# A change to a kernel

A Trainium2 kernel in Tile. Each change is traced through the code before it is run; then its result is given, and at the end why.

## The inputs

The reference program's inputs, by name, type and shape:

~~~text
L0_attn_a_x: float32 [4, 512, 128]
L0_attn_a_W: float32 [400, 128]
L0_attn_b_Wi: float32 [128, 128]
L0_attn_b_Wf: float32 [128, 128]
L0_attn_b_Wg: float32 [128, 128]
L0_attn_b_conv_i: float32 [128, 4]
L0_attn_b_conv_f: float32 [128, 4]
L0_attn_b_g_norm_weight: float32 [128]
L0_attn_b_Wo: float32 [128, 128]
L0_ffn_gate_w: float32 [8, 128]
L0_ffn_expert_bias: float32 [8]
L0_ffn_w1: float32 [8, 128, 352]
L0_ffn_w2: float32 [8, 352, 128]
L0_ffn_w3: float32 [8, 128, 352]
~~~

## The kernel

This version passes the check below. Parts that the changes do not touch are left out, as marked.

~~~python
from contextlib import ExitStack
import concourse.bass as bass
import concourse.tile as tile
from concourse import mybir
from concourse.masks import make_identity
from concourse._compat import with_exitstack
FP = mybir.dt.float32
BF = mybir.dt.bfloat16
I32 = mybir.dt.int32
AF = mybir.ActivationFunctionType
ALU = mybir.AluOpType
AX = mybir.AxisListType
PSUM = bass.MemoryType.PSUM
P = 128
# ... lines 15 to 21 left out
class Val:
    def __init__(self, kind, tile=None):
        self.kind, self.t = kind, tile
        self.users, self.end, self.slot = 0, 0.0, None
        self.parts = {}
class Op:
    def __init__(self, engs, fn, vals, pri, late, size, table):
        self.engs, self.fn, self.vals, self.pri, self.late = engs, fn, vals, pri, late
        self.size, self.table = size, table
        self.preds, self.succs, self.waits = set(), [], 0
        self.ready, self.fin, self.eng = 0.0, 0.0, None
class Plan:
# ... lines 34 to 37 left out
        self.pairs = [[0.0, 0.0, t] for t in pairs]
        self.ops = []
        self.table = "ln"
        self.sent = 0
        self.log, self.fills = [], []
    def op(self, engs, fn, r=(), w=(), pri=0.0, late=None, after=(), hold=(), size=0.0,
           table=None):
        vals = list(hold)
        for v in hold:
            v.users += 1
        o = Op(dict(engs), fn, vals, pri, late, size, table)
        o.preds.update(after)
        for how, items in ((0, r), (1, w)):
            for it in items:
                v, part = it if isinstance(it, tuple) else (it, None)
                if v not in vals:
                    vals.append(v)
                    v.users += 1
                hit = v.parts if part is None else [p for p in (part, None) if p in v.parts]
                for p in hit:
                    o.preds.update(v.parts[p][0])
                    if how:
                        o.preds.update(v.parts[p][1])
        for how, items in ((0, r), (1, w)):
            for it in items:
                v, part = it if isinstance(it, tuple) else (it, None)
                if how:
                    if part is None:
                        v.parts = {}
                    v.parts[part] = ([o], [])
                else:
                    if part is None and v.parts:
                        for p in v.parts:
                            v.parts[p][1].append(o)
                    else:
                        v.parts.setdefault(part, ([], []))[1].append(o)
        o.preds.discard(o)
        self.ops.append(o)
        return o
    def room(self, v):
        if v.kind == "b1":
            got = [
                (max(p[h], 0.0), p[1 - h] is not None, i, h)
                for i, p in enumerate(self.pairs) for h in range(2) if p[h] is not None
            ]
        elif v.kind == "b2":
            got = [
                (max(p[0], p[1]), False, i, 0)
                for i, p in enumerate(self.pairs) if p[0] is not None and p[1] is not None
            ]
        else:
            got = [(s[0], False, i, 0) for i, s in enumerate(self.free[v.kind]) if s[0] is not None]
        return got
# ... lines 91 to 93 left out
    def take(self, v, t):
        at, _, _, i, h = self.pick(v, t)
# ... lines 96 to 113 left out
    def run(self):
# ... lines 115 to 118 left out
        ready = sorted((o for o in self.ops if not o.waits), key=lambda o: o.pri)
# ... lines 120 to 141 left out
            o.fn({"PE": self.nc.tensor, "DVE": self.nc.vector, "ACT": self.nc.scalar,
                  "POOL": self.nc.gpsimd, "SP": self.nc.sync}[e])
# ... lines 144 to 160 left out
    def lull(self, t0, t1):
        n = int(((t1 - t0) * self.PART - 0.1) / self.FILL)
        free = [(p[h], i, h) for i, p in enumerate(self.pairs) for h in range(2)
                if p[h] is not None and p[h] <= t0 + 0.1]
        if t1 - t0 < self.LULL or n < 1 or t0 < 2.5 or not free:
            return
        _, i, h = min(free)
        for _ in range(n):
            self.nc.tensor.matmul(self.pairs[i][2][:, h, 0 : self.idle.shape[1]], self.idle, self.idle,
                                  start=True, stop=True)
        self.pairs[i][h] = t0 + n * self.FILL
        self.fills.append((t0, t1, n))
    def choose(self, ready, clock, keep):
        now = min(clock.values())
        kept = set()
        cand = {e: [] for e in clock}
        for o in ready:
            at = o.ready
            need = [v for v in o.vals if v.kind and v.slot is None]
            ok = True
            if need:
                groups = {"ps" if v.kind in ("b1", "b2") else v.kind for v in need}
                if groups & kept:
                    continue
# ... lines 185 to 199 stand in the diff
            cand[e].append((max(clock[e], at), o))
        best = None
        for e, cs in cand.items():
            if not cs:
                continue
            first = min(s for s, _ in cs)
            for s, o in cs:
                if s <= first + 0.15:
                    if best is None or s < best[0]:
# ... lines 209 to 232 left out
):
    nc = tc.nc
    B, T, C = x.shape
    NB = T // P
    NH = W.shape[0] - 3 * C
    HS = C // NH
    HV = HS + 1
    NG = NH // 4
    NE, _, HID = w1.shape
# ... lines 242 to 245 left out
    HT = B // 2 * NB
    ALL = (2 * HT * P + NE * (P - 1)) // P
    NS = min(most, ALL)
    tagn = "all" if over is None else ""
# ... lines 250 to 254 left out
    assert T == 4 * P and C == P and HS == 8 and NH == 16
    const = ctx.enter_context(tc.tile_pool(name="const", bufs=1))
    psum = ctx.enter_context(tc.tile_pool(name="psum", bufs=1, space=PSUM))
    def tile_of(shape, nm, dt=FP):
        return const.tile(shape, dt, tag=nm, name=nm)
    def many(nm, n, shape, dt=FP):
        return [tile_of(shape, f"{nm}{k}", dt) for k in range(n)]
    banks = psum.tile([P, 8, T], FP, tag="ps", name="ps")
# ... lines 263 to 277 stand in the diff
            "G3": many("G3_", 2, [P, 3, NB * NH], BF),
            "GT": many("GT_", 2, [NB * NH, 3, P], BF),
            "st": many("st", 6, [P, NB, 10]),
            "yb": many("yb", 3, [P, 2, NB * 4 * 2 * HV]),
            "xb": many("xb", 4, [P, GR, RW]),
            "y": many("y", 10, [P, C]),
            **{f"xk{k}": xkt[k : k + 1] for k in range(4)},
            "sm": many("sm", 28, [P, (NB + 1) * NE]),
            "big": many("big", 1, [P, NS * NE]),
            "of": many("of", 2, [P, NS], I32),
            "sl": many("slt", 4, [P, 2 * NB], I32),
            "h2": many("h2_", 6, [P, 2, NB * NE]),
            "hot": many("hot", 2, [P, NB + 1, NE], BF),
        },
        pairs_ps,
    )
    plan.nc = nc
    op = plan.op
    def fixed(shape, nm, dt=FP):
        return Val(None, tile_of(shape, nm, dt))
# ... lines 298 to 306 stand in the diff
        return {"DVE": ve(n, True), "ACT": act(n)}
    def flex(n):
        return {"DVE": ve(n) + 0.1, "POOL": pool(n)}
    def pe(n, passes=2):
        return passes * (0.03 + n * 0.0008)
    def pb(n):
        return 0.03 + n * 0.0006
    def copy(e, dst, src):
        if e is nc.scalar:
            e.copy(dst, src)
        else:
            e.tensor_copy(dst, src)
    def fours(t):
        return t.rearrange("p (n c) -> p n c", n=NB)
    xs = [fixed([P, NB, C], f"x{b}") for b in range(B)]
    wnat = new("k2")
    wT = fixed([P, 4, P], "wT")
    wfk = fixed([P, CK, C], "wfk")
    gnat = fixed([NE, C], "gnat")
    gT = fixed([P, NE], "gT")
    bias8 = fixed([P, NE], "bias8")
    we = fixed([P, NE, WE], "we")
    hw = fixed([P, 4, C], "hw")
    cw = fixed([P, 2, CK], "cw")
    gn = fixed([P, 1], "gn")
    gn2 = fixed([P, 1], "gn2")
    zero = fixed([P, RW], "zero")
# ... lines 334 to 345 stand in the diff
    def sp(fn, r=(), w=(), pri=0.0, late=2.2, after=(), cost=0.5, size=0.1, q="SP"):
        return op({q: cost}, fn, r, w, pri, late, after, size=size)
    PRE, LATER, INIT = -5000.0, -4000.0, -2500.0
    sp(lambda e: e.dma_start(out=xs[0].t, in_=x[0].rearrange("(n p) c -> p n c", p=P)),
       w=[xs[0]], pri=PRE, size=1.3)
    sp(lambda e: (
        e.dma_start(out=fours(wnat.t)[:, 0:3, :], in_=W[0 : 3 * C, :].rearrange("(k p) c -> p k c", p=P)),
        e.dma_start(out=fours(wnat.t)[:NH, 3, :], in_=W[3 * C : 3 * C + NH, :]),
# ... lines 354 to 357 left out
    def pl(fn, r=(), w=(), pri=PRE, n=128):
        return op({"POOL": pool(n)}, fn, r, w, pri)
# ... lines 360 to 362 left out
        base=0, channel_multiplier=-1), r=[ones], w=[upto], pri=PRE + 2)
    pl(lambda e: e.affine_select(
        out=after_.t, in_=ones.t, pattern=[[-1, P]], compare_op=ALU.is_gt, fill=0.0,
        base=0, channel_multiplier=1), r=[ones], w=[after_], pri=PRE + 3)
    op({"DVE": 0.2}, lambda e: e.memset(mhalf.t, -0.5), w=[mhalf], pri=PRE - 1)
# ... lines 368 to 375 stand in the diff
       r=[ident], w=[hsel], pri=INIT)
    for k, t in enumerate(padt):
        pl(lambda e, t=t: e.memset(t[:, 0:PAD], 0.0), w=[slots_v[6 + k]], n=32, pri=-600.0)
    for k, t in enumerate(xkt):
        pl(lambda e, t=t, k=k: e.iota(
            t[:, :, C : C + 1].rearrange("p n o -> p (n o)").bitcast(I32), pattern=[[P, NB]],
            base=k % 2 * HT * P + k // 2 * T, channel_multiplier=1), w=[slots_v[10 + k]], n=32, pri=-600.0)
# ... lines 383 to 388 left out
    op({"DVE": ve(P)}, lambda e: e.tensor_tensor(upto_b.t, upto.t, ident.t, ALU.subtract),
# ... lines 390 to 394 left out
    pl(lambda e: e.iota(eidx.t, pattern=[[1, NE]], base=-NE, channel_multiplier=0,
                        allow_small_or_imprecise_dtypes=True), w=[eidx], n=32, pri=-600.0)
    def initial(mark):
        for k, t in enumerate(vt):
# ... lines 399 to 404 stand in the diff
        for k, t in enumerate(gst):
            for u in range(2):
                op({"DVE": 1.76}, lambda e, t=t, u=u: e.memset(t[:, u], 1.0 - 2.0 * u),
                   w=[(slots_v[4 + k], u)], pri=INIT + 2 + u + 20 * k, after=mark)
    warm = new("b1")
    for k in range(14):
        op({"PE": 0.45}, lambda e: e.matmul(
            warm.t[:, 0:P], ones.t, ones.t, start=True, stop=True), r=[ones], w=[warm], pri=INIT)
    pw = new("b1")
    op({"PE": 0.8}, lambda e: [
        e.transpose(fours(pw.t)[:, k, :], fours(wnat.t)[:, k, :], ident.t) for k in range(3)
    ] + [e.transpose(fours(pw.t)[:, 3, :NH], fours(wnat.t)[:NH, 3, :], ident.t[:NH, :NH])],
       r=[wnat, ident], w=[pw], pri=PRE)
    op({"ACT": act(400)}, lambda e: (
        e.copy(wT.t[:, 0:3, :], fours(pw.t)[:, 0:3, :]), e.copy(wT.t[:, 3, :NH], fours(pw.t)[:, 3, :NH])
    ), r=[pw], w=[wT], pri=PRE)
    def later(mark):
        a = [mark]
# ... lines 423 to 425 left out
        ), w=[gnat, bias8], pri=LATER, after=a, cost=1.0)
# ... lines 427 to 460 left out
        op({"DVE": 0.2}, lambda e: e.tensor_copy(gT.t, pw2.t[:, 0:NE]), r=[pw2], w=[gT], pri=LATER)
        op({"DVE": 0.2}, lambda e: e.tensor_scalar(gn2.t, gn.t, -0.5, None, ALU.mult),
           r=[gn], w=[gn2], pri=LATER)
        dg = new("k2")
        op({"POOL": pool(T)}, lambda e: e.tensor_tensor(
            dg.t.rearrange("p (k c) -> p k c", k=CK),
            ident.t.unsqueeze(1).to_broadcast([P, CK, C]),
            cw.t[:, 1, :].unsqueeze(2).to_broadcast([P, CK, C]), ALU.mult),
           r=[ident, cw], w=[dg], pri=-600.0)
# ... lines 470 to 472 left out
        op({"DVE": ve(T, True)}, lambda e: e.tensor_tensor(
            wfk.t, pc.t.rearrange("p (k c) -> p k c", k=CK),
            hw.t[:, 1, :].unsqueeze(1).to_broadcast([P, CK, C]), ALU.mult),
           r=[pc, hw], w=[wfk], pri=-600.0)
    def normed(b, dst, part, pri, start=()):
        st = new("st")
        xb = xs[b]
        for n in range(NB):
            op({"DVE": 0.21}, lambda e, n=n: e.bn_stats(st.t[:, n, 0:6], xb.t[:, n, :]),
               r=[xb], w=[(st, n)], pri=pri, after=start)
        op({"DVE": 0.3}, lambda e: [e.bn_aggr(st.t[:, n, 6:8], st.t[:, n, 0:6]) for n in range(NB)],
           r=[st], w=[st], pri=pri)
        op({"POOL": 1.4}, lambda e: (
            e.tensor_scalar(st.t[:, :, 8], st.t[:, :, 7], LN_EPS, None, ALU.add),
            e.tensor_tensor(st.t[:, :, 9], st.t[:, :, 8], mhalf.t[:, 0:1].to_broadcast([P, NB]), ALU.pow),
        ), r=[st, mhalf], w=[st], pri=pri)
        op({"DVE": 0.2}, lambda e: e.scalar_tensor_tensor(
            st.t[:, :, 8], st.t[:, :, 6], -1.0, st.t[:, :, 9], ALU.mult, ALU.mult), r=[st], w=[(st, "b")], pri=pri)
        last = None
        for n in range(NB):
            to = lambda n=n: dst.t[:, part * T + n * P : part * T + (n + 1) * P]
            last = op({"DVE": 0.32, "ACT": 0.4}, lambda e, n=n, to=to: (
                e.activation(to(), xb.t[:, n, :], AF.Identity, scale=st.t[:, n, 9:10], bias=st.t[:, n, 8:9])
                if e is nc.scalar else
                e.tensor_scalar(to(), xb.t[:, n, :], st.t[:, n, 9:10], st.t[:, n, 8:9], ALU.mult, ALU.add)),
               r=[st, xb], w=[(dst, part * NB + n)], pri=pri)
# ... lines 499 to 505 stand in the diff
        ], r=[(src, part * NB + n) for n in range(NB)] + [ident], w=[ps], pri=pri, hold=[dst])
        op(either(T), lambda e: copy(e, dst.t[:, at : at + T], ps.t), r=[ps], w=[(dst, part)], pri=pri)
    pairs = [(i, j) for j in range(NB - 1) for i in range(j + 1, NB)]
    NF = NB - 1
    n0, n1, n2 = NB * NH, NF * NH, (NF - 1) * NH
    made = {}
    lns, exps, tanhs, silus = [], [], [], []
    done = {}
    def gates(b, pri):
        for n in (4 * (b - 2) + 3,):
            start = [done[n]] if n in done else []
        xn, xnT = new("k2"), new("k2")
        made_norm = normed(b, xn, 0, pri, start)
        if b == 0:
# ... lines 520 to 526 stand in the diff
        pr = new("b2")
        wg = wT.t.rearrange("p k c -> p (k c)")[:, 2 * P : 3 * P + NH]
        p4 = lambda: pr.t.rearrange("p k (u c) -> p (k u) c", u=2)
        op({"PE": 1.05}, lambda e: [
            e.matmul(p4()[:, n, 0 : P + NH], xnT.t[:, n * P : (n + 1) * P], wg, start=True, stop=True)
            for n in range(NB)
        ], r=[wT, xnT], w=[pr], pri=pri, hold=[lq, v])
        op(either(T), lambda e: copy(e, qT.t, pp.t[:, 0, :]), r=[pp], w=[qT], pri=pri)
        op(either(T), lambda e: copy(e, kf.t, pp.t[:, 1, :]), r=[pp], w=[kf], pri=pri)
        r4 = lambda: p4()[:, :, P : P + NH]
        lo = lambda: lq.t[:, 0, :].rearrange("p (n h) -> p n h", n=NB)
        ng = lambda: lq.t[:, 1, :].rearrange("p (n h) -> p n h", n=NB)
        op({"DVE": 0.45}, lambda e: (
            e.tensor_scalar(lo(), r4(), 0.0, None, ALU.min),
            e.scalar_tensor_tensor(ng(), lo(), 2.0, r4(), ALU.mult, ALU.subtract),
        ), r=[pr], w=[lq], pri=pri)
        lns.append(op({"ACT": 0.6}, lambda e: (
            e.activation(lq.t[:, 1, :], lq.t[:, 1, :], AF.Exp),
            e.activation(lq.t[:, 1, :], lq.t[:, 1, :], AF.Ln, bias=ones.t[:, 0:1]),
        ), r=[lq, ones], w=[lq], pri=pri))
        for n in range(NB):
            op(either(P), lambda e, n=n: copy(
# ... lines 549 to 554 stand in the diff
        G3, rest, ab = new("G3"), new("rest"), new("ab")
        op({"PE": 0.9}, lambda e: (
            e.matmul(pg.t[:, 0:n0], upto.t, lq.t[:, 0, :], start=True, stop=True),
            e.matmul(pg.t[:, n0 : n0 + n1], after_.t, lq.t[:, 0, 0:n1], start=True, stop=True),
# ... lines 559 to 566 stand in the diff
            e.tensor_copy(G3.t[:, 1, :], rest.t),
            e.tensor_tensor(G3.t[:, 2, :], rest.t, G3.t[:, 1, :], ALU.subtract),
        ), r=[pg], w=[G3, rest], pri=pri)
        op({"ACT": 0.3}, lambda e: e.activation(ab.t, pg.t[:, NH : NH + P], AF.Exp),
           r=[pg], w=[ab], pri=pri)
        p3, GT = new("b1"), new("GT")
        p3v = lambda: p3.t[0 : NB * NH, 0 : 3 * P].rearrange("p (r t) -> p r t", r=3)
        op({"PE": 0.35}, lambda e: [
            e.matmul(p3v()[:, k, :], G3.t[:, k, :], identb.t, start=True, stop=True) for k in range(3)
        ], r=[G3, identb], w=[p3], pri=pri, hold=[GT])
        op(either(3 * P), lambda e: copy(e, GT.t, p3v()), r=[p3], w=[GT], pri=pri)
        gd = Val(None, tc.dram_tile([NB * NH, 3, P], BF, name=f"gd{tagn}{b}"))
        sp(lambda e: e.dma_start(out=gd.t, in_=GT.t), r=[GT], w=[gd], pri=pri)
# ... lines 580 to 590 stand in the diff
        for k, (i, j) in enumerate(pairs):
            near = i == j + 1
            by = NF + j if near else 2 * NF + i - 2
            op({"POOL": 0.5, "DVE": 0.3}, lambda e, k=k, j=j, near=near, by=by: e.tensor_tensor(
                o.t[:, k, :, 0::2, :],
# ... lines 596 to 610 stand in the diff
        kT = new("k2")
# ... lines 612 to 721 stand in the diff
        ods, oos, pt, yb = new("k2"), new("k2"), new("b2"), new("yb")
        op(either(NF * P), lambda e: copy(e, oos.t[:, 0 : NF * P], oo.t[:, 0 : NF * P]),
# ... lines 724 to 733 stand in the diff
        ptv = lambda: p8().rearrange("p n (h w) -> p n h w", h=4)
        y4 = lambda: yb.t[:, 0, :].rearrange("p (n h w) -> p n h w", n=NB, h=4)
        yo = lambda: yb.t[:, 1, 0 : NF * 4 * W2].rearrange("p (n h w) -> p n h w", n=NF, h=4)
        op({"DVE": 0.35}, lambda e: e.tensor_tensor(
            yo().rearrange("p n h (e w) -> p (n h) e w", e=2),
            ptv()[:, NB : 2 * NB - 1, :, 0:W2].rearrange("p n h (e w) -> p (n h) e w", e=2),
            ab.t.rearrange("p (k h) -> p k h", h=NH)[:, 0:NF, :]
            .rearrange("p n (h m e) -> p (n h) m e", h=4, e=2)[:, :, m, :]
            .unsqueeze(3).to_broadcast([P, 4 * NF, 2, HV]), ALU.mult),
           r=[(pt, 1), ab], w=[(yb, 1)], pri=pri)
        op({"DVE": 0.2}, lambda e: e.tensor_copy(y4()[:, 0], ptv()[:, 0, :, 0:W2]),
           r=[(pt, 0)], w=[(yb, 0)], pri=pri)
        op({"DVE": 0.4}, lambda e: e.tensor_tensor(
            y4()[:, 1:], ptv()[:, 1:NB, :, 0:W2], yo(), ALU.add),
           r=[(pt, 0), (yb, 1)], w=[(yb, 0)], pri=pri)
        yv = lambda: yb.t[:, 0, :].rearrange("p (k e w) -> p k e w", e=2, w=HV)
        rc = lambda: yb.t[:, 1, 0 : 8 * NB].rearrange("p (k e) -> p k e", e=2)
        xv = lambda: xs[b].t.rearrange("p n (h m f) -> p (n h) m f", h=4, m=2)[:, :, m, :]
        op({"DVE": 0.35}, lambda e: e.reciprocal(rc(), yv()[:, :, :, HS]),
           r=[(yb, 0)], w=[(yb, 1)], pri=pri)
        op({"DVE": 0.45}, lambda e: e.tensor_tensor(
            yv()[:, :, :, 0:HS], yv()[:, :, :, 0:HS],
            rc().unsqueeze(3).to_broadcast([P, 4 * NB, 2, HS]), ALU.mult),
           r=[(yb, 1), (yb, 0)], w=[(yb, 0)], pri=pri)
        op({"DVE": 0.65}, lambda e: e.tensor_tensor(
            xv().rearrange("p k (e d) -> p k e d", e=2), xv().rearrange("p k (e d) -> p k e d", e=2),
            yv()[:, :, :, 0:HS], ALU.add),
           r=[(yb, 0), (xs[b], m)], w=[(xs[b], m)], pri=pri)
# ... lines 762 to 771 left out
    def route(gen, q, i, pri):
# ... lines 773 to 788 left out
        def dve(fn, r, w, pri=pri, cost=0.2):
# ... lines 790 to 793 left out
        both = lambda t: g3(t).unsqueeze(1).to_broadcast([P, 2, NB, NE])
        h4 = lambda v: v.t.rearrange("p k (n e) -> p k n e", e=NE)
        k2 = lambda v: v.t[:, 0 : 2 * NB].rearrange("p (k n) -> p k n", k=2)
# ... lines 797 to 800 left out
        op({"ACT": 0.27}, lambda e: e.activation(
            sc.t[:, 0 : NB * NE], sc.t[:, 0 : NB * NE], AF.Exp), r=[sc], w=[sc], pri=pri,
           table=("exp", "ln"))
# ... lines 804 to 875 left out
        else:
            base, free, end0, ex0 = firsts[nm]
            rem, over_, go = sm(), sm(), sm()
# ... lines 879 to 888 left out
        at, slot = new("h2"), new("sl")
# ... lines 890 to 925 left out
    def turn(gen, q, j):
        n = FIRST + j // PER
        return [done[min(n, B * NG - 1)]] if (gen, q) == (1, 0) else []
    def experts(gen, q, pri):
        nm = f"{gen}_{q}"
# ... lines 931 to 933 left out
        scat, sins, seconds = [], [], []
        regs = {}
        why = "the expert was limited to the last"
        for u in range((NS + GR - 1) // GR):
            n = min(GR, NS - u * GR)
            xb, xT = new("xb"), new("k2")
            p0 = pri + 3.0 * u
            def load(e, xb=xb, u=u, n=n):
                ld = e.dma_start(
                    out=xb.t[:, 0:n, :],
                    in_=xgv.t[u * GR * P : (u * GR + n) * P, :].rearrange("(n p) c -> p n c", p=P))
                for i in pins:
                    tc.add_manual_dep(
                        ld.ins, i.name,
                        mybir.DependencyInfo(mybir.DependencyClass.Sync, mybir.DependencyReason.DATA),
# ... lines 949 to 955 stand in the diff
               r=[px], w=[xT], pri=p0 - 1.0)
            for k in range(n):
                j = u * GR + k
                pj = pri + 0.75 * j
                if j % 2 == 0:
                    def load_regs(e, j=j):
                        m = min(2, NS - j)
                        _, vals = nc.values_load_multi_w_load_instructions(
                            offs.t[0:1, j : j + m], engines=[ET.PE], min_val=0,
                            max_val=(NE - 1) * WE, skip_runtime_bounds_check_because=why)
                        for d in range(m):
                            regs[j + d] = nc.s_assert_within(
                                vals[d], 0, (NE - 1) * WE, skip_runtime_bounds_check_because=why)
                    rl = op({"PE": 0.1}, load_regs, r=[offs], pri=pj - 1.5,
# ... lines 970 to 976 stand in the diff
                ], r=[xT, we], w=[ph], pri=pj, after=[rl] + turn(gen, q, j), hold=[sl, h] + [th] * early)
                if early:
                    tanhs.append(op({"ACT": act(HID)}, lambda e, ph=ph, th=th: e.activation(
                        th.t[:, 0:HID], ph.t[:, 0, 0:HID], AF.Tanh, scale=0.5),
                        r=[ph], w=[th], pri=pj, table=("exp", "silu")))
                    op({"DVE": ve(HID, True)}, lambda e, ph=ph, th=th, sl=sl: e.scalar_tensor_tensor(
                        sl.t[:, 0:HID], th.t[:, 0:HID], 1.0, ph.t[:, 0, 0:HID], ALU.add, ALU.mult),
                       r=[th, ph], w=[sl], pri=pj)
                else:
                    silus.append(op({"ACT": act(HID)}, lambda e, ph=ph, sl=sl: e.activation(
                        sl.t[:, 0:HID], ph.t[:, 0, 0:HID], AF.Silu),
                        r=[ph], w=[sl], pri=pj, table=("silu",)))
# ... lines 989 to 1000 stand in the diff
                ], r=[hT, we], w=[hp], pri=pj - 0.3))
                half = 0.5 if early else 1.0
                op({"ACT": 0.27, "DVE": ve(C, True)}, lambda e, hp=hp, y=y, half=half: (
                    e.activation(y.t, hp.t[:, NF_ * P : NF_ * P + C], AF.Copy, scale=half)
                    if e is nc.scalar else
                    e.tensor_scalar(y.t, hp.t[:, NF_ * P : NF_ * P + C], half, None, ALU.mult)
                ), r=[hp], w=[y], pri=pj - 0.3)
                def scatter(e, k=k, xb=xb, y=y):
                    spaced(e)
                    d = e.indirect_dma_start(
                        out=ygv.t, out_offset=bass.IndirectOffsetOnAxis(
                            ap=xb.t[:, k, C : C + 1].bitcast(I32), axis=0),
                        in_=y.t, in_offset=None, bounds_check=NROW - 1, oob_is_err=False)
                    tc.declare_no_dep(d.ins, group=f"row_{tagn}{nm}", reason="no two results have the same row")
                    tc.add_to_no_dep_group(f"row_{tagn}{nm}", d.ins)
                    sins.append(d.ins)
                scat.append(op({"POOL": 1.05}, scatter, r=[y, xb], pri=pj - 0.3, late=2.3))
        sent[gen, q] = (scat, sins)
    def combine(gen, q, i, pri, store):
        scat, sins = sent[gen, q]
        ygv, b = yg[2 * (gen - 1) + q], seqs(q)[i]
        for k in range(2):
            yk = new("k2")
            def load(e, k=k, yk=yk):
                r0 = k * HT * P + i * T
# ... lines 1026 to 1033 left out
            op(flex(T) if store else {"DVE": ve(T)}, lambda e, yk=yk: e.tensor_tensor(xs[b].t, xs[b].t, fours(yk.t), ALU.add),
               r=[yk, xs[b]], w=[xs[b]], pri=pri)
# ... lines 1036 to 1038 left out
    def hgrn(b, pri):
# ... lines 1040 to 1042 left out
        pf, pi, pg = new("b1"), new("b1"), new("b1")
        acc, ft, fg, sg, u, o, o2 = (new("k2") for _ in range(7))
# ... lines 1045 to 1057 left out
            op({"DVE": 0.75}, lambda e, k=k: e.scalar_tensor_tensor(
                acc.t[:, PAD - k : T], pi.t[:, 0 : T - PAD + k], cw.t[:, 0, k : k + 1], acc.t[:, PAD - k : T],
                ALU.mult, ALU.add), r=[pi, cw, acc], w=[acc], pri=pri)
# ... lines 1061 to 1067 left out
        op({"DVE": ve(T)}, lambda e: e.scalar_tensor_tensor(
            u.t, ft.t, -1.0, u.t, ALU.add, ALU.mult), r=[ft, u], w=[u], pri=pri)
        op({"DVE": 1.1}, lambda e: e.tensor_tensor_scan(o.t, fg.t, u.t, 0.0, ALU.mult, ALU.add),
           r=[fg, u], w=[o], pri=pri)
# ... lines 1072 to 1074 left out
        op({"DVE": ve(T)}, lambda e: e.scalar_tensor_tensor(
            sg.t, o.t, gn2.t, sg.t, ALU.mult, ALU.mult), r=[o, gn2, sg], w=[sg], pri=pri)
# ... lines 1077 to 1087 left out
        op({"DVE": 0.2}, lambda e: e.tensor_scalar(
            rv(0), pss.t[:, 0:NB], 1.0 / (4 * C), RMS_EPS, ALU.mult, ALU.add), r=[pss], w=[rr], pri=pri)
        op({"POOL": 1.1}, lambda e: e.tensor_tensor(
            rv(1), rv(0), mhalf.t[:, 0:1].to_broadcast([P, NB]), ALU.pow), r=[rr, mhalf], w=[rr], pri=pri)
        for n in range(NB):
            op({"DVE": ve(P, True)}, lambda e, n=n: e.scalar_tensor_tensor(
                xs[b].t[:, n, :], pq.t[:, cols(n)], rv(1)[:, n : n + 1], xs[b].t[:, n, :],
                ALU.mult, ALU.add), r=[pq, rr, (xs[b], None) if n == 0 else (xs[b], ("n", n))],
               w=[(xs[b], None) if n == 0 else (xs[b], ("n", n))], pri=pri)
    if over is not None:
        op({"DVE": 0.1}, lambda e: e.memset(over[0], 0.0), w=[over_v], pri=INIT)
    with tc.manual_schedule():
# ... lines 1100 to 1105 left out
        mark = gates(0, -3000.0)
# ... lines 1107 to 1127 left out
            op({"DVE": 0.2}, lambda e: e.tensor_scalar(over[1], over[0], float(NS), None, ALU.is_gt),
               r=[over_v], w=[over_v], pri=1000.0)
# ... lines 1130 to 1145 left out
def kernel(**inputs):
# ... lines 1147 to 1153 left out
    for name in _INS:
        a = _np.ascontiguousarray(inputs[name])
        arrays[f"in_{name}_dram"] = a
        args.append(nc.dram_tensor(f"in_{name}_dram", a.shape, _mybir.dt.from_np(a.dtype), kind="ExternalInput").ap())
    for i, (shape, dtype) in enumerate(_OUTS):
        dt = _mybir.dt.from_np(_np.dtype(dtype))
        args.append(nc.dram_tensor(f"out_{i}_dram", shape, dt, kind="ExternalOutput").ap())
# ... lines 1161 to 1165 left out
~~~

## The check

Each version is built for the chip and then run in the instruction-level simulator with its race detector on. The run must end, and the outputs must be finite and agree with the reference within bounds. A version can fail by a data race, a semaphore race, a deadlock, NaN or inf, wrong values, a read of memory that it has not written, or a refusal by the build. The simulator fills memory that was never written with NaN and refuses most reads of bytes that still belong to an earlier tile. Tile gives a tile its slot at its first write; tiles of one tag take their slots in the order in which the code first writes them, while other ready work may be reordered; a deadlock over slots is found when the kernel is built.

## Change 1, to the kernel above

~~~diff
--- before.py
+++ after.py
@@ -185,15 +185,16 @@
                 for v in need:
                     if not self.room(v):
                         ok = False
-                n2 = [v for v in need if v.kind == "b2"]
-                if ok and len(n2) > 1 and len(self.room(n2[0])) < len(n2):
+                alike = [[v for v in need if v.kind == c] for c in {v.kind for v in need}]
+                alike = [vs for vs in alike if len(vs) > 1]
+                if ok and any(len(self.room(vs[0])) < len(vs) for vs in alike):
                     ok = False
                 if not ok:
                     if keep and at <= now + 2.0:
                         kept |= groups
                     continue
-                if len(n2) > 1:
-                    at = max(at, sorted(a for a, _, _, _ in self.room(n2[0]))[len(n2) - 1])
+                for vs in alike:
+                    at = max(at, sorted(a for a, _, _, _ in self.room(vs[0]))[len(vs) - 1])
                 for v in need:
                     at = max(at, self.pick(v, at)[0])
             e = min(o.engs, key=lambda e: max(clock[e], at) + o.engs[e] + BIAS[e])
@@ -263,15 +264,18 @@
     pairs_ps = [banks[:, 2 * k : 2 * k + 2, :] for k in range(4)]
     vt = many("v", 2, [P, NB, NH // 2, 3, HV])
     ot = many("vo", 2, [P, 6, NH // 2, 3, HV])
+    vst = many("vs", 2, [P, 2, NH // 2, 3, HV])
     gst = [tile_of([P, 2, 4, T], f"gst{k}", BF) for k in range(2)]
+    HP, W3 = P // 2, 3 * P
     padt = many("pd", 4, [P, PAD + T])
     xkt = many("xk", 4, [P, NB, RW])
     plan = Plan(
         {
-            "k2": many("k2_", 16, [P, T]),
+            "k2": many("k2_", 13, [P, T]),
+            "k1": many("k1_", 5, [P, 2 * P]),
             "k4": many("k4_", 6, [P, 2 * T]),
-            "dec": many("dec", 3, [P, 2 * T]),
-            "v": vt, "vo": ot, "gs": gst, "pad": padt,
+            "dec": many("dec", 4, [P, 2 * W3]),
+            "v": vt, "vs": vst, "vo": ot, "gs": gst, "pad": padt,
             "ab": many("ab", 3, [P, P]),
             "lq": many("lq", 2, [P, 2, NB * NH]),
             "rest": many("rest", 2, [P, NB * NH]),
@@ -298,9 +302,9 @@
     def new(kind):
         return Val(kind)
     def ve(n, ps=False):
-        return 0.12 + n * (0.00098 if ps else 0.0009)
+        return 0.14 + n * (0.00104 if ps else 0.0009)
     def act(n):
-        return 0.215 + n * 0.00071
+        return 0.16 + n * 0.00084
     def pool(n):
         return 0.3 + n * 0.0019
     def either(n):
@@ -334,12 +338,12 @@
     ident, ones, upto, after_, negm = (
         fixed([P, P], nm) for nm in ("ident", "ones", "upto", "after", "negm")
     )
-    negm4 = fixed([P, 4, P], "negm4", BF)
+    negd = fixed([P, W3], "negd", BF)
     identb, upto_b, ones_b = (fixed([P, P], nm, BF) for nm in ("identb", "upto_b", "ones_b"))
     mhalf, aeps = fixed([P, 1], "mhalf"), fixed([P, 1], "aeps")
     kidx, jidx, eidx = fixed([P, NB], "kidx"), fixed([P, NS], "jidx"), fixed([P, NE], "eidx")
     hsel = fixed([P, NG], "hsel")
-    slots_v = [Val(None, t) for t in vt + ot + gst + padt + xkt]
+    slots_v = [Val(None, t) for t in vt + ot + gst + padt + xkt + vst]
     xg = [Val(None, tc.dram_tile([ALL * P, RW], FP, name=f"xg{tagn}{k}")) for k in range(4)]
     yg = [Val(None, tc.dram_tile([NROW, C], FP, name=f"yg{tagn}{k}")) for k in range(4)]
     plan.idle = ones.t
@@ -368,8 +372,13 @@
     op({"DVE": 0.2}, lambda e: e.memset(aeps.t, ATT_EPS), w=[aeps], pri=PRE + 1)
     op({"DVE": ve(P)}, lambda e: e.tensor_scalar(negm.t, upto.t, -NEG, NEG, ALU.mult, ALU.add),
        r=[upto], w=[negm], pri=INIT)
-    op({"DVE": ve(T)}, lambda e: e.tensor_copy(
-        negm4.t, negm.t.unsqueeze(1).to_broadcast([P, 4, P])), r=[negm], w=[negm4], pri=INIT)
+    op({"DVE": 0.35}, lambda e: e.tensor_copy(
+        negd.t[:, 0 : 2 * P].rearrange("p (n c) -> p n c", c=HP),
+        negm.t[:, HP:P].unsqueeze(1).to_broadcast([P, 4, HP])), r=[negm], w=[(negd, 2)], pri=INIT)
+    for h in range(2):
+        op({"DVE": 0.22}, lambda e, rows=slice(h * HP, (h + 1) * HP): e.tensor_copy(
+            negd.t[rows, 2 * P : W3].rearrange("p (n c) -> p n c", c=HP),
+            negm.t[rows, rows].unsqueeze(1).to_broadcast([HP, 2, HP])), r=[negm], w=[(negd, h)], pri=INIT)
     op({"DVE": ve(P)}, lambda e: e.tensor_copy(identb.t, ident.t), r=[ident], w=[identb], pri=INIT)
     op({"DVE": ve(P)}, lambda e: e.tensor_reduce(
         hsel.t, ident.t.rearrange("p (j g d) -> p g j d", g=NG, d=HS), AX.XY, ALU.add),
@@ -399,6 +408,10 @@
             op({"POOL": 1.2}, lambda e, t=t: (
                 e.memset(t, 0.0), e.memset(t[:, :, :, 0::2, HS:HV], 1.0)),
                w=[slots_v[k]], pri=INIT + 20 * k, after=mark)
+        for k, t in enumerate(vst):
+            op({"POOL": 0.9}, lambda e, t=t: (
+                e.memset(t[HP:P], 0.0), e.memset(t[HP:P, :, :, 0::2, HS:HV], 1.0)),
+               w=[slots_v[14 + k]], pri=INIT + 20 * k, after=mark)
         for k, t in enumerate(ot):
             op({"POOL": 1.3}, lambda e, t=t: e.memset(t, 0.0), w=[slots_v[2 + k]],
                pri=INIT + 1 + 20 * k, after=mark)
@@ -499,7 +512,7 @@
         return last
     def turned(src, part, dst, at, pri):
         ps = new("b1")
-        op({"PE": 0.6}, lambda e: [
+        op({"PE": 0.46}, lambda e: [
             e.transpose(ps.t[:, n * P : (n + 1) * P],
                         src.t[:, part * T + n * P : part * T + (n + 1) * P], ident.t)
             for n in range(NB)
@@ -520,7 +533,7 @@
             initial([made_norm])
         turned(xn, 0, xnT, 0, pri)
         pp = new("b2")
-        qT, kf, lq, v = new("k2"), new("k2"), new("lq"), new("v")
+        qT, kf, lq, v, vs = new("k2"), new("k2"), new("lq"), new("v"), new("vs")
         op({"PE": 2 * pe(T)}, lambda e: [
             e.matmul(pp.t[:, w, :], wT.t[:, w, :], xnT.t, start=True, stop=True) for w in range(2)
         ], r=[wT, xnT], w=[pp], pri=pri, hold=[qT, kf])
@@ -549,6 +562,11 @@
                 e, v.t[:, n, :, 0::2, 0:HS],
                 p4()[:, n, 0:P].rearrange("p (m e d) -> p m e d", e=2, d=HS)),
                r=[pr] + slots_v[0:2], w=[(v, n)], pri=pri)
+        for n in range(1, NB, 2):
+            op({"DVE": 0.25}, lambda e, n=n: e.tensor_copy(
+                vs.t[HP:P, n // 2, :, 0::2, 0:HS],
+                p4()[0:HP, n, 0:P].rearrange("p (m e d) -> p m e d", e=2, d=HS)),
+               r=[pr] + slots_v[14:16], w=[(vs, n)], pri=pri)
         op({"DVE": 0.2}, lambda e: e.tensor_tensor(
             lq.t[:, 0, :], lq.t[:, 0, :], lq.t[:, 1, :], ALU.subtract), r=[lq], w=[lq], pri=pri)
         pg = new("b1")
@@ -559,8 +577,8 @@
             e.matmul(pg.t[:, n0 + n1 : n0 + n1 + n2], ones.t, lq.t[:, 0, NH : NH + n2],
                      start=True, stop=True),
         ), r=[upto, after_, ones, lq], w=[pg], pri=pri, hold=[G3, rest, ab])
-        gv = lambda t: t.rearrange("p (g j n) -> p g j n", g=NG, n=NB)
-        ge = lambda: pg.t[:, 0:n0].rearrange("p (n j g) -> p g j n", n=NB, g=NG)
+        gv = lambda t: t.rearrange("p (j g n) -> p j g n", g=NG, n=NB)
+        ge = lambda: pg.t[:, 0:n0].rearrange("p (n j g) -> p j g n", n=NB, g=NG)
         op({"DVE": 0.85}, lambda e: (
             e.tensor_copy(gv(G3.t[:, 0, :]), ge()),
             e.tensor_tensor(gv(rest.t), ge(), gv(G3.t[:, 0, :]), ALU.subtract),
@@ -580,11 +598,11 @@
         gs = new("gs")
         mark = None
         for n in range(NB):
-            rows = lambda n=n: gd.t.rearrange("(h n) r t -> n r h t", n=NB)[n]
+            rows = lambda n=n: gd.t.rearrange("(j h) r t -> j r h t", j=4)[n]
             for u in range(2):
                 r0 = 32 * n + 3 * u
                 mark = sp(lambda e, r0=r0, u=u, rows=rows: e.dma_start(
-                    out=gs.t[r0 : r0 + 3, u].rearrange("p g (j t) -> p (g j) t", t=P), in_=rows()),
+                    out=gs.t[r0 : r0 + 3, u].rearrange("p g (n t) -> p (g n) t", t=P), in_=rows()),
                    r=[gd, (slots_v[4], u), (slots_v[5], u)], w=[(gs, (n, u))], pri=pri + 0.1 * n)
         o = new("vo")
         a4 = lambda: ab.t.rearrange("p (k m e) -> p k m e", m=NH // 2, e=2)
@@ -596,15 +614,18 @@
                 v.t[:, j, :, 0::2, :] if near else o.t[:, k - 1, :, 0::2, :],
                 a4()[:, by, :, :].unsqueeze(3).to_broadcast([P, NH // 2, 2, HV]), ALU.mult),
                r=[ab] + ([(v, j)] if near else [(o, k - 1)]) + slots_v[2:4], w=[(o, k)], pri=pri + 0.2)
-        made[b] = (qT, kf, v, o, ab, gs)
+        made[b] = (qT, kf, v, vs, o, ab, gs)
         return mark
-    ROUND = (((0, 0, 4),), ((1, 1, 3), (3, 3, 1)), ((2, 2, 2),))
-    AT = {(t, 0): (0, t * P) for t in range(NB)}
-    AT.update({(1, 1): (1, 0), (2, 1): (1, P), (3, 1): (1, 2 * P), (3, 3): (1, 3 * P)})
-    AT.update({(2, 2): (2, 0), (3, 2): (2, P)})
+    NEAR = [(n * P, P, n * P + HP, 0, n * HP) for n in range(NB)]
+    NEAR += [(n * P, HP, n * P, n % 2 * HP, 2 * P + n // 2 * HP) for n in range(NB)]
+    ROUND = (
+        [(s0, sn, t0, HP, p0, c) for s0, sn, t0, p0, c in NEAR] + [(2 * P, P, W3, P, 0, W3)],
+        [(0, P, P, W3, 0, 0), (P, P, 2 * P, P, 0, W3)],
+    )
+    AT = {(1, 0): (1, 0), (2, 0): (1, P), (3, 0): (1, 2 * P), (2, 1): (1, W3), (3, 2): (0, W3), (3, 1): (2, 0)}
     accs = {}
     def attend(b, g, pri):
-        qT, kf, v, o, ab, gs = made[b]
+        qT, kf, v, vs, o, ab, gs = made[b]
         m, ev = g // 2, g % 2
         n_ = 4 * b + g
         start = [done[n_ - 2]] if n_ > 1 else []
@@ -612,110 +633,101 @@
         op({"POOL": 1.56, "DVE": 0.42}, lambda e: e.tensor_scalar(
             kT.t, kf.t, hsel.t[:, g : g + 1], None, ALU.mult), r=[kf, hsel], w=[kT], pri=pri - 1.0, after=start)
         dec = [new("dec") for _ in range(2)]
+        tiles = {}
+        def square(rnd, pa, n):
+            op({"ACT": act(n) + 0.13}, lambda e: e.activation(pa.t, pa.t, AF.Square, bias=aeps.t),
+               r=[pa, aeps], w=[(pa, "o"), (pa, "d")], pri=pri - 0.55 + 0.2 * rnd)
         def decay(half):
             pd = new("b2")
             def go(e):
                 for k in range(2):
-                    e.matmul(pd.t[:, k, :], identb.t, negm4.t, start=True, stop=False)
-                for hh in range(4):
+                    e.matmul(pd.t[:, k, 0:W3], identb.t, negd.t, start=True, stop=False)
+                for s0, sn, t0, p0, c in NEAR:
                     for k in range(2):
-                        r, t = 32 * (2 * half + k), slice(hh * P, (hh + 1) * P)
-                        e.matmul(pd.t[:, k, t], gs.t[r : r + 6, 0, g, t], gs.t[r : r + 6, 1, g, t],
-                                 start=False, stop=(hh == 3))
-            op({"PE": 1.2}, go, r=[identb, negm4] + [(gs, (2 * half + k, u)) for k in range(2) for u in range(2)],
-               w=[pd], pri=pri - 0.4, after=start, hold=[dec[half]])
-            exps.append(op({"ACT": act(2 * T)}, lambda e: e.activation(
-                dec[half].t, pd.t.rearrange("p k t -> p (k t)"), AF.Exp),
-               r=[pd], w=[dec[half]], pri=pri - 0.4, table=("ln", "exp")))
-        tiles = {}
+                        r = 32 * (2 * half + k)
+                        e.matmul(pd.t[p0 : p0 + sn, k, c : c + HP], gs.t[r : r + 6, 0, g, s0 : s0 + sn],
+                                 gs.t[r : r + 6, 1, g, t0 : t0 + HP], start=False, stop=(c == 2 * P + HP))
+                for k in range(2):
+                    r = slice(32 * (2 * half + k), 32 * (2 * half + k) + 32)
+                    e.matmul(pd.t[:, k, W3:T], kT.t[r, P : 2 * P], qT.t[r, W3:T], start=True, stop=True)
+            pa = new("k1")
+            tiles[2, half] = (pa, lambda: pa.t.rearrange("p (u c) -> p u c", u=2))
+            op({"PE": 1.2}, go,
+               r=[identb, negd, kT, qT] + [(gs, (2 * half + k, u)) for k in range(2) for u in range(2)],
+               w=[pd], pri=pri - 0.4, after=start, hold=[dec[half], pa])
+            exps.append(op({"ACT": act(2 * W3)}, lambda e: e.activation(
+                dec[half].t.rearrange("p (k c) -> p k c", k=2), pd.t[:, :, 0:W3], AF.Exp),
+               r=[pd], w=[dec[half]], pri=pri - 1.4, table=("ln", "exp")))
+            op({"ACT": act(2 * P)}, lambda e: e.activation(tiles[2, half][1](), pd.t[:, :, W3:T], AF.Abs),
+               r=[pd], w=[pa], pri=pri - 1.4)
+            square(2, pa, 2 * P)
         def scores(rnd, pri):
-            n = sum(tn for _, _, tn in ROUND[rnd]) * P
+            n = T
             sps = [new("b2") for _ in range(2)]
-            pas = [new("k4" if n == T else "k2") for _ in range(2)]
+            pas = [new("k4") for _ in range(2)]
             def go(e):
-                c = 0
-                for s, t0, tn in ROUND[rnd]:
+                for s0, sn, t0, tn, p0, c in ROUND[rnd]:
                     for hh in range(4):
                         r = slice(32 * hh, 32 * hh + 32)
-                        e.matmul(sps[hh // 2].t[:, hh % 2, c : c + tn * P],
-                                 kT.t[r, s * P : (s + 1) * P], qT.t[r, t0 * P : (t0 + tn) * P],
-                                 start=True, stop=True)
-                    c += tn * P
-            op({"PE": 1.5 * n / T + 0.05}, go, r=[kT, qT], w=sps, pri=pri, after=start, hold=pas)
+                        e.matmul(sps[hh // 2].t[p0 : p0 + sn, hh % 2, c : c + tn],
+                                 kT.t[r, s0 : s0 + sn], qT.t[r, t0 : t0 + tn], start=True, stop=True)
+            op({"PE": 0.95}, go, r=[kT, qT], w=sps, pri=pri, after=start, hold=pas)
             for pr in range(2):
                 pa = pas[pr]
                 view = lambda pa=pa: pa.t.rearrange("p (u c) -> p u c", u=2)
                 tiles[rnd, pr] = (pa, view)
-                op({"DVE": ve(2 * n, True) + 0.02, "ACT": act(2 * n) - 0.05}, lambda e, pr=pr, view=view: (
+                op(either(2 * n), lambda e, pr=pr, view=view: (
                     e.activation(view(), sps[pr].t[:, :, 0:n], AF.Abs)
                     if e is nc.scalar else e.tensor_scalar(
                         view().bitcast(I32), sps[pr].t[:, :, 0:n].bitcast(I32), 0x7FFFFFFF, None,
                         ALU.bitwise_and)
                 ), r=[sps[pr]], w=[pa], pri=pri + 0.05)
-                op({"ACT": act(2 * n)}, lambda e, pa=pa: e.activation(
-                    pa.t, pa.t, AF.Square, bias=aeps.t), r=[pa, aeps], w=[(pa, "o"), (pa, "d")],
-                   pri=pri + 0.05)
+                square(rnd, pa, 2 * n)
             return n
-        def fade(rnd, pr, pri):
-            pa, view = tiles[rnd, pr]
-            hs = slice(2 * pr, 2 * pr + 2)
-            dv = lambda h: dec[h].t.rearrange("p (k h c) -> p k h c", k=2, h=4)
-            if rnd == 1:
-                for k in range(2):
-                    op(flex(2 * P), lambda e, k=k: e.tensor_tensor(
-                        view()[:, :, 3 * k * P : (3 * k + 1) * P],
-                        view()[:, :, 3 * k * P : (3 * k + 1) * P], dv(k)[:, 1, hs, :], ALU.mult),
-                       r=[dec[k], (pa, "d")], w=[(pa, ("d", k))], pri=pri)
-            else:
-                op(flex(2 * P), lambda e: e.tensor_tensor(
-                    view()[:, :, 0:P], view()[:, :, 0:P], dv(rnd // 2)[:, 0, hs, :], ALU.mult),
-                   r=[dec[rnd // 2], (pa, "d")], w=[(pa, "d")], pri=pri)
+        def fade(pr, pri):
+            pa, view = tiles[0, pr]
+            op({"DVE": ve(2 * W3) + 0.1, "POOL": 2.4}, lambda e: e.tensor_tensor(
+                view()[:, :, 0:W3], view()[:, :, 0:W3], dec[pr].t.rearrange("p (u c) -> p u c", u=2), ALU.mult),
+               r=[dec[pr], (pa, "d")], w=[(pa, "d")], pri=pri)
         if ev == 0:
             accs[b, m] = (new("b1"), new("b1"))
         od, oo = accs[b, m]
+        def lanes(t, rows, k, hh):
+            return t[rows, k, 2 * hh + m].rearrange("p k w -> p (k w)")[:, HV * ev : HV * ev + 2 * HV]
+        def near(pri):
+            lo, hi, full = slice(0, HP), slice(HP, P), slice(0, P)
+            jobs = [(v, lo, n, 2 * P + n // 2 * HP, 2 * n) for n in range(0, NB, 2)]
+            jobs += [(v, full, n, n * HP, 2 * n + 1) for n in range(NB)]
+            jobs += [(vs, hi, n, 2 * P + n // 2 * HP, 2 * n) for n in range(1, NB, 2)]
+            def go(e):
+                for x, rows, n, c, to in jobs:
+                    for hh in range(4):
+                        e.matmul(od.t[32 * hh : 32 * hh + 2 * HV, to * HP : (to + 1) * HP],
+                                 lanes(x.t, rows, n // 2 if x is vs else n, hh),
+                                 tiles[0, hh // 2][1]()[rows, hh % 2, c : c + HP],
+                                 start=(ev == 0 and to == 0), stop=(ev == 1), skip_group_check=True)
+            return op({"PE": 1.0}, go, r=[(tiles[0, pr][0], "d") for pr in range(2)] + [v, vs], w=[od], pri=pri)
         def values(jobs, pri):
-            same = jobs[0][0] == jobs[0][1]
-            acc = od if same else oo
             def go(e):
                 for i, j in jobs:
                     rnd, c = AT[i, j]
                     for hh in range(4):
-                        rows = slice(32 * hh, 32 * hh + 2 * HV)
-                        p = tiles[rnd, hh // 2][1]()[:, hh % 2, c : c + P]
-                        s = v.t[:, i] if same else o.t[:, pairs.index((i, j))]
-                        s = s[:, 2 * hh + m].rearrange("p k w -> p (k w)")
-                        s = s[:, HV * ev : HV * ev + 2 * HV]
-                        if same:
-                            e.matmul(od.t[rows, i * P : (i + 1) * P], s, p,
-                                     start=(ev == 0 and i == 0), stop=(ev == 1),
-                                     skip_group_check=True)
-                        else:
-                            e.matmul(oo.t[rows, (i - 1) * P : i * P], s, p,
-                                     start=(ev == 0 and (i, j) == (1, 0)),
-                                     stop=(ev == 1 and j == i - 1), skip_group_check=True)
-            need = []
-            for i, j in jobs:
-                rnd = AT[i, j][0]
-                for pr in range(2):
-                    part = "o" if not same else ("d", i // 2) if rnd == 1 else "d"
-                    need.append((tiles[rnd, pr][0], part))
-            return op({"PE": 0.35 * len(jobs)}, go, r=need + [v if same else o], w=[acc], pri=pri)
+                        e.matmul(oo.t[32 * hh : 32 * hh + 2 * HV, (i - 1) * P : i * P],
+                                 lanes(o.t, slice(0, P), pairs.index((i, j)), hh),
+                                 tiles[rnd, hh // 2][1]()[:, hh % 2, c : c + P],
+                                 start=(ev == 0 and (i, j) == (1, 0)),
+                                 stop=(ev == 1 and j == i - 1), skip_group_check=True)
+            return op({"PE": 0.26 * len(jobs)}, go, r=[(tiles[AT[j][0], pr][0], "o") for j in jobs for pr in range(2)] + [o],
+                      w=[oo], pri=pri)
         decay(0)
-        for rnd in range(3):
-            scores(rnd, pri - 0.6 + 0.2 * rnd)
+        scores(0, pri - 0.6)
         decay(1)
-        values([(1, 0), (2, 0), (3, 0)], pri)
+        scores(1, pri - 0.4)
         for pr in range(2):
-            fade(0, pr, pri)
-        values([(0, 0)], pri)
-        values([(2, 1), (3, 1)], pri + 0.1)
-        for pr in range(2):
-            fade(1, pr, pri + 0.1)
-        values([(1, 1), (3, 3)], pri + 0.2)
-        values([(3, 2)], pri + 0.2)
-        for pr in range(2):
-            fade(2, pr, pri + 0.2)
-        done[n_] = values([(2, 2)], pri + 0.2)
+            fade(pr, pri)
+        values([(1, 0), (2, 0), (3, 0), (2, 1)], pri)
+        near(pri + 0.1)
+        done[n_] = values([(3, 1), (3, 2)], pri + 0.2)
         if ev == 0:
             return
         pri += 0.3
@@ -724,10 +736,10 @@
            r=[oo], w=[oos], pri=pri)
         op(either(T), lambda e: copy(e, ods.t, od.t), r=[od], w=[ods], pri=pri)
         p8 = lambda: pt.t.rearrange("p k (n c) -> p (k n) c", c=P)
-        op({"PE": 0.45}, lambda e: [
+        op({"PE": 0.35}, lambda e: [
             e.transpose(p8()[:, NB + i, :], oos.t[:, i * P : (i + 1) * P], ident.t) for i in range(NF)
         ], r=[oos, ident], w=[(pt, 1)], pri=pri, hold=[yb])
-        op({"PE": 0.6}, lambda e: [
+        op({"PE": 0.46}, lambda e: [
             e.transpose(p8()[:, i, :], ods.t[:, i * P : (i + 1) * P], ident.t) for i in range(NB)
         ], r=[ods, ident], w=[(pt, 0)], pri=pri, hold=[yb])
         W2 = 2 * HV
@@ -949,7 +961,7 @@
                         reason="every row is in its place")
             sp(load, r=[xgv], w=[xb], pri=p0 - 4.0, after=puts, size=1.3)
             px = new("b1")
-            op({"PE": 0.13 * n}, lambda e, xb=xb, px=px, n=n: [
+            op({"PE": 0.11 * n}, lambda e, xb=xb, px=px, n=n: [
                 e.transpose(px.t[:, k * P : (k + 1) * P], xb.t[:, k, 0:C], ident.t) for k in range(n)
             ], r=[xb, ident], w=[px], pri=p0 - 1.0, hold=[xT])
             op(either(n * P), lambda e, px=px, xT=xT, n=n: copy(e, xT.t[:, 0 : n * P], px.t[:, 0 : n * P]),
@@ -970,7 +982,7 @@
                             after=seconds[j - 6 : j - 5] if j >= 6 else [])
                 early = bool(turn(gen, q, j)) and turn(gen, q, j)[0] is not done[B * NG - 1]
                 ph, sl, th, h, hT, hp, y = (new(t) for t in ("b2", "k2", "k2", "k2", "k2", "b1", "y"))
-                op({"PE": 1.34}, lambda e, j=j, k=k, ph=ph, xT=xT: [
+                op({"PE": 1.2}, lambda e, j=j, k=k, ph=ph, xT=xT: [
                     e.matmul(ph.t[:, w, 0:HID], xT.t[:, k * P : (k + 1) * P],
                              wf[:, bass.ds(regs[j] + w * HID, HID)], start=True, stop=True)
                     for w in range(2)
@@ -989,12 +1001,12 @@
                 op({"DVE": ve(HID, True) + 0.03}, lambda e, ph=ph, sl=sl, h=h: e.tensor_tensor(
                     h.t[:, 0:HID], sl.t[:, 0:HID], ph.t[:, 1, 0:HID], ALU.mult),
                    r=[sl, ph], w=[h], pri=pj)
-                op({"PE": 0.4}, lambda e, h=h, hp=hp: [
+                op({"PE": 0.34}, lambda e, h=h, hp=hp: [
                     e.transpose(hp.t[0:fn, f0 : f0 + P], h.t[:, f0 : f0 + fn], ident.t) for f0, fn in FCH
                 ], r=[h, ident], w=[hp], pri=pj - 0.3, hold=[hT, y])
                 op(either(NF_ * P), lambda e, hp=hp, hT=hT: copy(
                     e, hT.t[:, 0 : NF_ * P], hp.t[:, 0 : NF_ * P]), r=[hp], w=[hT], pri=pj - 0.3)
-                seconds.append(op({"PE": 0.79}, lambda e, j=j, hp=hp, hT=hT: [
+                seconds.append(op({"PE": 0.68}, lambda e, j=j, hp=hp, hT=hT: [
                     e.matmul(hp.t[:, NF_ * P : NF_ * P + C], hT.t[0:fn, kk * P : (kk + 1) * P],
                              wf[0:fn, bass.ds(regs[j] + 2 * HID + kk * C, C)],
                              start=(kk == 0), stop=(kk == NF_ - 1)) for kk, (f0, fn) in enumerate(FCH)
~~~

### Trace

1. The hunks, in order.
   - `choose`: the two-`b2` room test becomes a test over every repeated kind.
   - Pools: `vst` is new; `k2` goes 16 to 13, `k1` is new (5), `dec` goes 3 to 4 with width 768.
   - Cost formulas change.
   - `negd` replaces `negm4`, and `slots_v` gains 14 and 15.
   - `negd` fills and `vst` memsets are added.
   - `turned` cost changes.
   - `gates`: `vs` copies, and G3/gd/gs reordered from (g j n) to (j g n).
   - `attend`: `NEAR`, `ROUND`, `AT`, `decay`, `scores`, `fade`, `near` and `values` are rewritten.
   - Later costs change.

2. `choose`. `scores` needs two `b2` and two `k4`. `alike` holds both lists, and `room` returns 4-tuples for every kind, so `sorted(a for a, _, _, _ in ...)[len(vs) - 1]` indexes safely once the length test has passed. An op whose slots do not suffice is deferred rather than admitted, so this is stricter in the right direction.

3. Can the smaller pools lock the plan? `after=start` uses `done[n_ - 2]`, so about two attends are in flight. Each takes two `dec` (4 of 4), two `k1` (4 of 5) and four `k4`, taken two at a time: two attends can hold 2+2, leaving 2 for one second round, which then finishes. The old third round used `k2` for its two tiles, and the new `tiles[2, half]` use `k1`, which pays for much of the cut of three. Eight `k2` in `hgrn` fit in 13. The full `k2` lifetime sum rests on omitted lines; no cycle shows.

4. Space per partition: `k2` −6144, `k1` +5120, `dec` 12288 to 12288, `vs` 2·1728 = +3456, `negd` 768 against 1024 = −256. The net is +2176 bytes, which is small.

5. `NEAR` geometry. For n=0: (0,128,64,0,0) and (0,64,0,0,256). For n=1: (128,128,192,0,64) and (128,64,128,64,256). For n=3: (384,128,448,0,192) and (384,64,384,64,320). Columns 0..255 therefore carry all s against late t. Columns 256..383 carry early s against early t, even n on partitions 0..63 and odd n on 64..127. Every cell of 128×384 is covered.

6. Does the mask match? `negd[:, 0:256]` is `negm[:, 64:128]` four times. `negd[rows, 256:384]` is `negm[rows, rows]` for rows 0:64 and 64:128; both are the causal 64×64 triangle. The reader names `negd` whole, and `hit = v.parts if part is None` picks up parts 2, 0 and 1. Closed.

7. gs reorder. G3 columns become j·16+g·4+n, so GT and gd rows carry that order. `"(j h) r t -> j r h t"` gives [3,16,128] per j, and the destination `"p g (n t) -> p (g n) t"` is [3,16,128] with the same (g n). Row r = 32·(2·half+k) is thus head hh, and `t0 = n*P+...` selects block n. Rows 0-2 give G_s·(−1) and rows 3-5 give 1·G_t, the intended difference. The dependency parts `(gs, (2 * half + k, u))` equal the writer's `(n, u)`, with n now counting j.

8. PSUM in `decay`. The identity matmul uses `start=True` on columns 0:384 of each bank k, setting bits on all four quadrants. `NEAR` adds with `start=False`. `stop` is true at c=320, that is n=2 (quadrants 0,1) and n=3 (quadrants 2,3), so each quadrant's group is closed. Then `kT` writes 384:512 with `start=True`, clearing the bank's bits. Does that destroy sums? The Trainium skill's PSUM page states that only bits are cleared, not data, and nothing accumulates in 0:384 afterwards. Bank k is written in turn by K=128, K=6 at r, and K=32 at the same r, so no two distinct narrow row tiles share it.

9. `scores`. Each hh has its own bank: `sps[hh // 2]`, index hh%2. Round 0 fills 0:384 by `NEAR` and 384:512 with s block 2, t block 3, matching `AT[3,2]=(0,W3)`. Round 1 holds s0 against t1..3, then s1 against t2, matching (1,0),(2,0),(3,0),(2,1). `tiles[2, half]` holds s1 against t3 for (3,1). All six off-diagonal pairs appear once in `values`.

10. `dec[half]` written as (k c) with c=384 is read in `fade` as (u c) for the same head pair. Only columns 0:384 are faded, so (3,2) stays unfaded, as part "o". `square` writes both "o" and "d", `fade` reads and writes "d", and `near` reads "d".

11. `vs`: who writes its bytes? The memset covers `t[HP:P]` with ones in `HS:HV`; DVE copies p4 rows 0:64 of odd n into rows 64:128, slot n//2. `near` reads only `hi` rows of `vs`. Rows 0:64 are never written and never read. The slot indices count 2+2+2+4+4=14, so `slots_v[14:16]` is right. The copy has one PSUM input starting at partition 0 and an output starting at 64; DVE reading PSUM is allowed, and the starts are quadrant aligned.

12. `near` operands. `lo`: v rows 0:64 against tile rows 0:64, n=0,2. `full`: columns n·64. `hi`: `vs` rows 64:128 against tile rows 64:128, n=1,3. Stationary and moving operands share partitions, and `to` covers 0..7 once. The start flag fires at job n=0 for each hh, clearing quadrant hh before any other column of it is written; ev=1 then adds.

13. Do row tiles at 0 and at 64 collide in the od bank? The PSUM page warns of two row tiles in one bank × quadrant. The job order is two lo, four full, two hi: sixteen K=128 matmuls, which use every row group, stand between lo and hi. Between one `near`'s hi and the next one's lo on that od, the K=128 `values` of the attend are expected, though issue order there is the planner's. A small doubt remains.

14. Rows 18..31 of each quadrant of od are copied to `ods` without a matmul into them; their M is 18 in both versions, and the transposed columns used stop at `0:W2`. Where those bank bytes first get values is among omitted lines or earlier bank users.

15. Weighing: masks, indices, heads, parts and bits all agree. The riskiest new access is the `kT` matmul with `start=True` into a bank holding finished sums, closed by the stops at n=2 and n=3 and by bits-only clearing. Residual risk lies in slot planning with 13 `k2` and in the row-tile order on od. A pass is expected.

Verdict before the run: it passes the check (chance of passing: 75 in 100).

### Result

The version failed with a data race.

~~~text
PsumBankConflict: PSUM bank conflict (core 0): PE WRITE(ps_66) and the earlier PE WRITE(ps_66) both use PSUM bank 6, partitions 0-31, and nothing orders them: the earlier instruction is PE instruction #342 and engine PE is only synchronized with PE instructions through #293. PSUM collision: two Tensor Engine matmuls from different row tiles (stationary operands at SBUF partitions 0 and 64, tiling mode 64x32) write the same PSUM bank quadrant (partitions 0-17 and 0-17) without ordering. The PE array runs different row tiles of one tiling mode concurrently; on trn2 this is NRT error 1004 (PSUM_COLLISION) at 4 or more fp32 columns per matmul and silently wrong sums at 1-2 columns.
Prior Instruction I-682 :  PE Matmult out=[dt.float32@ps_66_set+3328:[[4096, 18], [1, 64]]] in=[dt.float32@k4_0_101_set+320:[[1024, 64], [1, 64]], dt.float32@v0_67_set+432:[[864, 64], [1, 18]]] start_tensor_calc=False stop_tensor_calc=False tile_size=(64, 32) tile_position=(0, 0) 
Current Instruction I-702 :  PE Matmult out=[dt.float32@ps_66_set+3200:[[4096, 18], [1, 64]]] in=[dt.float32@k4_0_101_set+65792:[[1024, 64], [1, 64]], dt.float32@vs0_71_set+27648:[[432, 64], [1, 18]]] start_tensor_calc=False stop_tensor_calc=False tile_size=(64, 32) tile_position=(64, 0) 
~~~

## Trying a fix

Step 13 raised this pair but let the sixteen full matmuls separate it. I-682 is the `lo` job n=2, hh=0: row tile 0, column 3328 - 3072 = 256 of bank 6. I-702 is the `hi` job n=1, hh=0: row tile 64, column 128. Both come from the new `jobs` list and write `od` on quadrant 0 in the mode 64x32. Twenty places of queue order separate them, yet PE is synchronized only through #293. The same pair meets across the two `near` calls of one `od`. The two row tiles can be given different banks. `oo` uses only columns 0:384, its other matmuls are K=128, and blocks 2 and 6 have no writer but `hi`; so `hi` can write `oo` columns 384:512, and the evacuation can put both blocks into `ods`.

~~~diff
--- before.py
+++ after.py
@@ -702,10 +702,11 @@
             def go(e):
                 for x, rows, n, c, to in jobs:
+                    acc, at = (oo, c + P) if x is vs else (od, to * HP)
                     for hh in range(4):
-                        e.matmul(od.t[32 * hh : 32 * hh + 2 * HV, to * HP : (to + 1) * HP],
+                        e.matmul(acc.t[32 * hh : 32 * hh + 2 * HV, at : at + HP],
                                  lanes(x.t, rows, n // 2 if x is vs else n, hh),
                                  tiles[0, hh // 2][1]()[rows, hh % 2, c : c + HP],
                                  start=(ev == 0 and to == 0), stop=(ev == 1), skip_group_check=True)
-            return op({"PE": 1.0}, go, r=[(tiles[0, pr][0], "d") for pr in range(2)] + [v, vs], w=[od], pri=pri)
+            return op({"PE": 1.0}, go, r=[(tiles[0, pr][0], "d") for pr in range(2)] + [v, vs], w=[od, oo], pri=pri)
         def values(jobs, pri):
             def go(e):
@@ -733,7 +734,13 @@
         pri += 0.3
         ods, oos, pt, yb = new("k2"), new("k2"), new("b2"), new("yb")
-        op(either(NF * P), lambda e: copy(e, oos.t[:, 0 : NF * P], oo.t[:, 0 : NF * P]),
-           r=[oo], w=[oos], pri=pri)
-        op(either(T), lambda e: copy(e, ods.t, od.t), r=[od], w=[ods], pri=pri)
+        halves = lambda t: t.rearrange("p (u k c) -> p u k c", u=2, c=HP)
+        op(either(T), lambda e: (
+            copy(e, oos.t[:, 0 : NF * P], oo.t[:, 0 : NF * P]),
+            copy(e, halves(ods.t)[:, :, 2, :], oo.t[:, W3:T].rearrange("p (u c) -> p u c", u=2)),
+        ), r=[oo], w=[oos, (ods, 1)], pri=pri)
+        op(either(T), lambda e: (
+            copy(e, halves(ods.t)[:, :, 0:2, :], halves(od.t)[:, :, 0:2, :]),
+            copy(e, halves(ods.t)[:, :, 3, :], halves(od.t)[:, :, 3, :]),
+        ), r=[od], w=[(ods, 0)], pri=pri)
         p8 = lambda: pt.t.rearrange("p k (n c) -> p (k n) c", c=P)
         op({"PE": 0.35}, lambda e: [
~~~

Row tile 64 now writes only `oo`, row tile 0 only `od`. `near` writes `oo` after the `values` call whose (1,0) start clears each quadrant's bits, so even heads overwrite and odd heads add. The transposes read both parts of `ods`. New risks are the op that may need two `k2` slots at once, and rows 18 to 31 of `oo` columns 384:512, read as `od` rows already were. A value error hidden by the race also remains possible. Chance of passing: 77 in 100.

The patched version passed the check.

The pass bears out the cause: the 64-row tiles at 0 and 64 now write different banks, which cures the fault; it was not run on a chip. Given up are the single copy into `ods`, now three, and some freedom of order, since `near` and `values` now both write `oo`. No other printed place shows the pair.

## Why change 1 failed

The Trainium skill's PSUM page decides the case: different row tiles may not access one bank at the same time, and software has to keep them apart. Tile adds nothing beyond queue order between two TensorE accesses to one bank of one tile with only matmuls between them, as here. Before the change, every matmul into `od` contracted over all 128 partitions, so it had one row position. Whether the full-height matmuls in between would avert harm on a chip is unclear.

The trace in hindsight. Step 13 reached the right pair and closed it wrongly: "sixteen K=128 matmuls, which use every row group, stand between lo and hi". It took the use of every row group for an ordering of the 64-row tiles on either side. The PSUM page leaves that synchronization to software, and the printed job list issues both row positions inside a single `go`, which puts no wait between them.

The same step left the `hi` jobs of ev=0 against the `lo` jobs of ev=1 to `values` matmuls that it merely expected. That second meeting was not reported by the run, and it is gone in the patched version, where the two kinds of job write different banks in both calls. Step 15 then called the `kT` matmul the riskiest access and demoted the row tiles to residual risk.

The job list in step 12 already held what a repair needs: each `to` has one kind of job, so the blocks of `hi` can move to another bank without splitting a sum.

To carry over. When a change makes matmuls of one tiling mode take stationary operands that start at different partitions, list every PSUM bank × quadrant that two of these row tiles write. Give each of these row tiles its own bank or require a synchronization between them, and do not count intervening full-height matmuls as one. The full-height matmuls are of another mode: in the patched version they share `oo` with the `hi` jobs, and the check passes.
